# A change to a kernel

A Trainium2 kernel in raw Bass. Each change is traced through the code before it is run; then its result is given, and at the end why.

## The inputs

From the reference program:

~~~python
kernel_name = 'mk_gnn_resnorm_d4_gnn_r8_f6b61e'
~~~

The reference program's inputs, by name, type and shape:

~~~text
x: float32 [12500, 128]
src: int32 [200000]
dst: int32 [200000]
edge_type_200: int32 [200000]
L0_gnn_W: float32 [128, 128]
L1_gnn_W1r: float32 [128, 128]
L1_gnn_W1i: float32 [128, 128]
L1_gnn_b1r: float32 [128]
L1_gnn_b1i: float32 [128]
L1_gnn_t1r: float32 []
L1_gnn_t1i: float32 []
L1_gnn_eb1r: float32 [128]
L1_gnn_eb1i: float32 [128]
L1_gnn_W2r: float32 [128, 128]
L1_gnn_W2i: float32 [128, 128]
L1_gnn_b2r: float32 [128]
L1_gnn_b2i: float32 [128]
L1_gnn_t2r: float32 []
L1_gnn_t2i: float32 []
L1_gnn_eb2r: float32 [128]
L1_gnn_eb2i: float32 [128]
L2_gnn_emb_rel: float32 [200, 128]
L2_gnn_loop_weight: float32 [128, 128]
L2_gnn_attn_fc_w: float32 [128, 384]
L2_gnn_attn_fc2_w: float32 [1, 128]
L3_gnn_W1: float32 [128, 128]
L3_gnn_b1: float32 [128]
L3_gnn_W2: float32 [128, 128]
L3_gnn_b2: float32 [128]
~~~

## The kernel

This version passes the check below. Parts that the changes do not touch are left out, as marked.

~~~python
from contextlib import ExitStack
import numpy as np
import concourse.bass as bass
from concourse import mybir
F32 = mybir.dt.float32
BF16 = mybir.dt.bfloat16
I32 = mybir.dt.int32
U32 = mybir.dt.uint32
ALU = mybir.AluOpType
ACT = mybir.ActivationFunctionType
AX = mybir.AxisListType
P = 128
NODES, EDGES, D = 12500, 200000, 128
RELATIONS = 200
NODE_TILES = -(-NODES // P)
LAST_ROWS = NODES - (NODE_TILES - 1) * P
PADDED_NODES = NODE_TILES * P
EDGE_ROWS = -(-EDGES // P)
STEPS = EDGE_ROWS + NODE_TILES - 1
# ... lines 20 to 23 left out
DEG = 2 * EDGES // NODES
LANE = DEG * P
# ... lines 26 to 32 left out
PIECES = 3
AW = 136
A_DEN, A_NMAX, A_NORM, A_SDST = D, D + 1, D + 2, D + 2 + PIECES
GATHER_WORDS = 2048
GATHER_SLOTS = 14
STEP_SLOTS = 8
TILE_SLOTS = 8
FEW_SLOTS = 4
GATHER_LEAD = 4
T3W = 132
MASK = 2.0 ** 100
NO_MAX = 2.0 ** 80
EPS = 1e-5
ROOT = float(np.sqrt(np.float64(DEG)))
# ... lines 47 to 49 left out
N_LOADS = 3 + 9 + 3 + 5 + 2 + 2 + 4
TURN_BANKS = LANE // (4 * P)
# ... lines 52 to 57 stand in the diff
        self.sem, self.n = sem, 0
    def up(self):
        self.n += 1
        return 1
class Rings:
    def __init__(self, sems, passes):
        self.sems, self.slots, self.base = sems, {}, {}
        used = [0] * len(sems)
        for name, slots, gathers in passes:
            self.slots[name], self.base[name] = slots, list(used)
# ... lines 68 to 88 left out
def sort_table():
    table, buffer, done, turns, turned = [], 0, 0, 0, False
# ... lines 91 to 115 left out
    return table, buffer, done, turns
SORT, SORTED, SORT_DONE, SORT_TURNS = sort_table()
SORT_STAGES = len(SORT) + 1 + DEG // 4
# ... lines 119 to 122 left out
def program(nc, stack, a, out):
    def sb(name, shape, dt=F32):
# ... lines 125 to 133 stand in the diff
    edge_type = sb("edge_type", [P, STEP_COLS], BF16)
    tile_row = sb("tile_row", [1, STEP_COLS], I32)
    gather_ring = sb("gather_ring", [P, GATHER_WORDS])
    onehot = sb("onehot", [P, STEP_SLOTS, P])
    ident = sb("ident", [P, P])
# ... lines 139 to 141 left out
    iota_half = sb("iota_half", [P, P], BF16)
    norm_parts = sb("norm_parts", [P, NODE_TILES, 4], BF16)
    wide_few = sb("wide_few", [P, FEW_SLOTS, 2 * D])
    turned_few = sb("turned_few", [P, FEW_SLOTS, 2 * D])
    narrow_few = sb("narrow_few", [P, FEW_SLOTS, D])
    wide_many, turned_many, narrow_many = (
        keys[0][:, at * TILE_SLOTS * D:(at + n) * TILE_SLOTS * D].rearrange("p (s c) -> p s c", s=TILE_SLOTS)
        for at, n in ((0, 2), (2, 1), (3, 1)))
    small = sb("small", [P, TILE_SLOTS, 16])
# ... lines 151 to 158 left out
    b1 = sb("b1", [P, 2 * D])
    b2 = sb("b2", [P, 2 * D])
    eb1 = sb("eb1", [P, 2 * D])
# ... lines 162 to 165 left out
    inv_deg = sb("inv_deg", [P, NODE_TILES])
    norm_src = sb("norm_src", [P, NODE_TILES])
# ... lines 168 to 171 left out
    first_row = sb("first_row", [P, D])
    bank_all = [stack.enter_context(nc.psum_tensor(f"bank{i}", [P, 512], F32)) for i in range(8)]
# ... lines 174 to 180 stand in the diff
    def x_tile(t):
# ... lines 182 to 188 stand in the diff
    prep_products = sem("tensor_prep_products")
    prep_copies = sem("scalar_prep_copies")
    evolved = sem("scalar_evolution_steps")
    bounds_landed = sem("boundary_rows_landed")
    edges_landed = [sem(f"edge_rows_landed{i}") for i in range(2)]
# ... lines 194 to 200 stand in the diff
    step_summed = sem("step_summed")
    step_added = sem("step_added")
    sort_stepped = sem("sort_steps")
# ... lines 204 to 207 left out
    tile_a = sem("tile_first_product")
    tile_a_copied = sem("tile_first_copied")
    tile_b = sem("tile_second_product")
    tile_b_out = sem("tile_second_out")
    tile_c = sem("tile_third_product")
    tile_c_copied = sem("tile_third_copied")
    tile_d = sem("tile_fourth_product")
    tile_d_out = sem("tile_fourth_out")
    tile_end = sem("tile_vector_end")
    ln_in = sem("norm_input_made")
# ... lines 218 to 221 left out
    ln_out = sem("norm_result_made")
    row_stored = [sem(f"tile_row_stored{i}") for i in range(TILE_SLOTS)]
# ... lines 224 to 229 stand in the diff
    side_loaded = sem("side_src_loaded")
    parts_split = sem("norm_parts_split")
    score_steps = sem("score_split_steps")
# ... lines 233 to 252 left out
    def lap(stage, t):
        return stage * NODE_TILES + t + 1
# ... lines 255 to 314 left out
        for to, name in ((b1[:, 0:D], "L1_gnn_b1r"), (b1[:, D:], "L1_gnn_b1i"), (b2[:, 0:D], "L1_gnn_b2r"),
                         (b2[:, D:], "L1_gnn_b2i"), (eb1[:, 0:D], "L1_gnn_eb1r"), (eb1[:, D:], "L1_gnn_eb1i"),
                         (eb2[:, :], "L1_gnn_eb2r"), (l3b1[:, :], "L3_gnn_b1"), (l3b2[:, :], "L3_gnn_b2")):
# ... lines 318 to 339 left out
        e.iota(row_int, pattern=[[1, P]], base=0, channel_multiplier=0).then_inc(consts_made)
        e.iota(part_int, pattern=[[0, 1]], base=0, channel_multiplier=1).then_inc(consts_made)
        e.iota(j_part_int, pattern=[[P, STEP_GROUPS]], base=0, channel_multiplier=1).then_inc(consts_made)
        e.iota(s_int, pattern=[[1, STEP_COLS]], base=0, channel_multiplier=0).then_inc(consts_made)
# ... lines 344 to 432 left out
        A, B, Q, C, S, SA, CA, TMP, U, POS, NEG, K = range(12)
# ... lines 434 to 529 left out
        for source, rows, n in ((raw_w["L0_gnn_W"], P, 1), (raw_w["L1_gnn_W1r"], P, 1), (raw_w["L1_gnn_W1i"], P, 1),
                                (raw_w["L1_gnn_W2r"], P, 2), (raw_w["L1_gnn_W2i"], P, 2), (emb[0], P, 1),
                                (emb[1][0:REST, :], REST, 1)):
# ... lines 533 to 544 left out
        for rows, targets in ((P, ((w0T[:, :], 1.0),)), (P, ((w1T[:, 0:D], 1.0),)), (P, ((w1T[:, D:], 1.0),)),
                              (P, ((w2T_re[:, 0:D], 1.0), (w2T_im[:, D:], 1.0))),
                              (P, ((w2T_re[:, D:], 1.0), (w2T_im[:, 0:D], -1.0))),
                              (P, ((embT[:, 0:P], 1.0),)), (REST, ((embT[:, P:], 1.0),))):
# ... lines 549 to 568 left out
            e.wait_ge(prep_vector.sem, mark["rest", layer])
# ... lines 570 to 612 left out
    class Registers:
# ... lines 614 to 617 left out
        def parts(self, e, j, *columns):
# ... lines 619 to 621 left out
            scale, rows = (2, acc[:, :].bitcast(BF16)) if self.halves else (1, acc)
# ... lines 623 to 638 left out
    NBRS = SORT_DONE + 2
# ... lines 640 to 649 left out
                    e.wait_ge(prep_vector.sem, mark["keys"])
# ... lines 651 to 680 left out
    def sort_tensor(e):
# ... lines 682 to 695 left out
        for b in range(DEG // 4):
            e.wait_ge(sort_copied, TURN_BANKS * SORT_TURNS)
            e.wait_ge(sort_stepped, NBRS + max(0, b - 3))
            for i in range(4):
                e.transpose(tile_bank[b % 4][:, i * P:(i + 1) * P], by_slot[:, 4 * b + i, :],
                            ident[:, :]).then_inc(sort_turned)
            yield
    def sort_scalar(e):
        for what, b, _, buffer, done, turns, _ in SORT:
            if what == "turn":
                e.wait_ge(sort_stepped, done)
                e.wait_ge(sort_turned, 4 * (TURN_BANKS * turns + b + 1))
                e.activation(keys[1 - buffer][:, b * 4 * P:(b + 1) * 4 * P], tile_bank[b % 4][:, :],
                             ACT.Copy).then_inc(sort_copied)
# ... lines 710 to 715 stand in the diff
    def norm_aggr(e, stage, t, s):
        e.wait_ge(ln_stats, lap(stage, t))
        e.bn_aggr(small[:, s, 6:8], small[:, s, 0:6]).then_inc(ln_aggr)
    def norm_std(e, stage, t, s):
        e.wait_ge(ln_aggr, lap(stage, t))
        e.activation(small[:, s, 8:9], small[:, s, 7:8], ACT.Sqrt, bias=eps[:, :]).then_inc(ln_std)
    def norm_recip(e, stage, t, s):
        e.wait_ge(ln_std, lap(stage, t))
        e.reciprocal(small[:, s, 8:9], small[:, s, 8:9]).then_inc(ln_recip)
    def norm_out(e, stage, t, s, value, result):
        e.wait_ge(ln_recip, lap(stage, t))
        e.tensor_scalar(result, value, small[:, s, 6:7], small[:, s, 8:9], ALU.subtract, ALU.mult).then_inc(ln_out)
# ... lines 728 to 734 stand in the diff
            e.wait_ge(row_stored[s], stored(stage_tiles, t, slots))
# ... lines 736 to 738 left out
    def finish0_vector(e):
        degrees = acc[:, 0:NODE_TILES * AW].rearrange("p (t c) -> p t c", c=AW)[:, :, A_DEN]
# ... lines 741 to 743 left out
        e.reciprocal(inv_deg[:, :], norm_dst[:, :]).then_inc(deg_stepped)
# ... lines 745 to 747 left out
        for now in ends0():
# ... lines 749 to 762 left out
    def finish0_scalar(e):
        e.wait_ge(deg_stepped, 2)
        e.activation(norm_dst[:, :], norm_dst[:, :], ACT.Sqrt).then_inc(deg_rooted)
        for now in ends0():
# ... lines 767 to 772 left out
            if (t := due(now, 6, NODE_TILES, 2)) is not None:
                norm_std(e, 0, t, t % 8)
            if (t := due(now, 3, NODE_TILES, 2)) is not None:
                e.wait_ge(tile_b, t + 1)
                e.activation(narrow_many[:, t % 8, :], bank_all[t % 8][:, P:2 * P], ACT.Relu,
                             scale=inv_deg[:, t:t + 1]).then_inc(tile_b_out)
            if (t := due(now, 1, NODE_TILES, 2)) is not None:
                e.wait_ge(tile_a, t + 1)
                e.activation(turned_many[:, t % 8, 0:P], bank_all[t % 8][:, 0:P], ACT.Copy).then_inc(tile_a_copied)
# ... lines 782 to 787 stand in the diff
                e.matmul(bank_all[t % 8][:, 2 * P:], turned_many[:, t % 8, 0:P], w1T[:, :],
                         start=True, stop=True).then_inc(tile_d)
            if (t := due(now, 9, NODE_TILES, 2)) is not None:
                e.wait_ge(ln_out, lap(0, t))
                e.transpose(bank_all[t % 8][:, 0:P], x_tile(t), ident[:, :]).then_inc(tile_c)
            if (t := due(now, 2, NODE_TILES, 2)) is not None:
                e.wait_ge(tile_a_copied, t + 1)
                e.matmul(bank_all[t % 8][:, P:2 * P], turned_many[:, t % 8, 0:P], w0T[:, :],
                         start=True, stop=True).then_inc(tile_b)
# ... lines 797 to 804 left out
    def window_gpsimd(e, name, rows, width, lap_):
        slots = rings.slots[name]
        for i in range(NODE_TILES * DEG):
            t, k = divmod(i, DEG)
            if i >= slots:
                e.wait_ge(window_summed, lap_ * NODE_TILES * DEG + i - slots + 1)
            e.indirect_dma_start(ring_at(rings.slot(name, i), width, width), None, rows,
                                 bass.IndirectOffsetOnAxis(window_idx[:, k * NODE_TILES + t:k * NODE_TILES + t + 1], 0),
                                 bounds_check=rows.shape[0] - 1, oob_is_err=False).then_inc(
                rings.landed(name, i)[0], 16)
    def window_sum(e, name, width, i):
        t, k = divmod(i, DEG)
        e.wait_ge(*rings.landed(name, i))
        e.matmul(pass_bank[t % 2][:, 0:width], ident[:, :], ring_at(rings.slot(name, i), width, width),
                 start=(k == 0), stop=(k == DEG - 1)).then_inc(window_summed)
    def summed(lap_, t):
# ... lines 821 to 844 stand in the diff
            t, k = divmod(now, DEG)
            t -= 1
            if t < 0:
                yield
# ... lines 849 to 855 stand in the diff
                e.scalar_tensor_tensor(o, h, w[:, 0:1], eb1[:, :], ALU.mult, ALU.add).then_inc(mix_steps)
                e.wait_ge(mix_steps, steps + 1)
                e.scalar_tensor_tensor(o[:, re], h[:, im], w[:, 2:3], o[:, re], ALU.mult, ALU.add).then_inc(mix_steps)
                e.scalar_tensor_tensor(o[:, im], h[:, re], w[:, 1:2], o[:, im], ALU.mult, ALU.add).then_inc(mix_steps)
            if k == 2:
                e.wait_ge(window_summed, summed(0, t))
                e.wait_ge(mix_steps, steps + 3)
                e.scalar_tensor_tensor(o, sums[:, 0:2 * D], w[:, 3:4], o, ALU.mult, ALU.add).then_inc(mix_steps)
                e.wait_ge(mix_steps, steps + 4)
                e.scalar_tensor_tensor(o[:, re], sums[:, im], w[:, 5:6], o[:, re], ALU.mult, ALU.add).then_inc(mix_steps)
                e.scalar_tensor_tensor(o[:, im], sums[:, re], w[:, 4:5], o[:, im], ALU.mult, ALU.add).then_inc(mix_steps)
            if k == 6:
                e.wait_ge(tile_b, lap(1, t))
# ... lines 869 to 874 stand in the diff
                e.scalar_tensor_tensor(y, h[:, re], v[:, 3:4], y, ALU.mult, ALU.add).then_inc(ln_in)
                e.wait_ge(tile_d, lap(1, t))
# ... lines 877 to 882 stand in the diff
        e.wait_ge(tile_end, NODE_TILES)
        for now in range((NODE_TILES + 1) * DEG):
            t, k = divmod(now, DEG)
            if t < NODE_TILES:
                if k == 0 and t >= 2:
                    e.wait_ge(mix_steps, MIX * (t - 2) + 6)
                window_sum(e, "window1", 2 * D, now)
            t -= 1
            if t >= 0:
                s = t % 4
                bank, o = tile_bank[s], turned_few[:, s, :]
# ... lines 894 to 905 left out
        for now in range((NODE_TILES + 1) * DEG):
# ... lines 907 to 926 left out
    def hot_store(which, s):
        words = HIST_COLS * P // 2
        at = (2 * which + s) * words
# ... lines 930 to 992 left out
    def side_scalar(e):
# ... lines 994 to 996 left out
        e.activation(norm_src[:, :], norm_src[:, :], ACT.Sqrt).then_inc(side_rooted)
# ... lines 998 to 1000 left out
    def parts_vector(e):
        e.wait_ge(side_vector.sem, mark["side_end"])
        e.memset(norm_parts[:, :, :], 0.0).then_inc(parts_split)
# ... lines 1004 to 1104 stand in the diff
    edges_hot, nodes_hot = (keys[1][:, 3 * ring_words + i * ring_words // 2:][:, 0:ring_words // 2].bitcast(
        BF16).rearrange("p (s e) -> p s e", s=STEP_SLOTS) for i in range(2))
    ROW_COLS = T3W + 5
# ... lines 1108 to 1117 left out
        return bank_all[s][:, P:P + D + 1]
    def step_norms(s):
# ... lines 1120 to 1126 stand in the diff
            e.indirect_dma_start(ring_at(rings.slot("attention", j), ROW_COLS, T3W), None, attention_rows,
                                 bass.IndirectOffsetOnAxis(src_idx[:, j:j + 1], 0),
                                 bounds_check=PADDED_NODES - 1, oob_is_err=False).then_inc(
# ... lines 1130 to 1136 stand in the diff
                part, norms = late_regs.parts(e, j, (0, D + 1), (A_NORM, A_NORM + PIECES))
                e.wait_ge(a_summed, j + 1)
# ... lines 1139 to 1160 left out
            if (j := due(now, 4, STEPS, 2)) is not None:
                s = j % STEP_SLOTS
                l = step_small[:, s, 0:1]
                row = ring_at(rings.slot("attention", j), ROW_COLS, T3W)
# ... lines 1165 to 1176 left out
    def attention_tensor(e, regs):
        e.wait_ge(score_steps, ACC_READY)
        for now in steps_due():
            if (j := due(now, 14, STEPS, 2)) is not None:
                s = j % STEP_SLOTS
                row = ring_at(rings.slot("attention", j), ROW_COLS, T3W)
# ... lines 1183 to 1194 left out
            if (j := due(now, 3, STEPS, 2)) is not None:
                s = j % STEP_SLOTS
                parts = regs.parts(e, j, *((2 * A_SDST + i, 2 * A_SDST + i + 1) for i in range(PIECES)))
# ... lines 1198 to 1207 left out
        for now in steps_due():
# ... lines 1209 to 1232 left out
    def finish3_vector(e):
# ... lines 1234 to 1243 left out
        e.wait_ge(node_values, 3)
        e.scalar_tensor_tensor(conv_norm, conv_norm, 0.5 / MASK, norm_dst[:, :], ALU.mult, ALU.mult).then_inc(node_values)
# ... lines 1246 to 1251 stand in the diff
                if t == 0:
                    e.wait_ge(first_made, 3)
                e.wait_ge(ln_out, lap(2, t))
                e.scalar_tensor_tensor(v, first_row[:, :], conv_norm[:, t:t + 1], l3b1[:, :], ALU.mult,
                                       ALU.add).then_inc(tile_end)
            if (t := due(now, 6, NODE_TILES, 1)) is not None:
                norm_out(e, 2, t, t % 8, narrow_many[:, t % 8, :], x_tile(t))
# ... lines 1259 to 1262 left out
            if (t := due(now, 2, NODE_TILES, 1)) is not None:
                s = t % 8
                v, row = narrow_many[:, s, :], wide_many[:, s, 0:D]
# ... lines 1266 to 1272 stand in the diff
                    e.wait_ge(row_stored[t % 8], stored(STORES3, t - 8, 8))
                e.scalar_tensor_tensor(narrow_many[:, t % 8, :], acc_part(t, 0, D), inv_den[:, t:t + 1], x_tile(t),
                                       ALU.mult, ALU.add).then_inc(tile_d)
    own3 = [sem(f"attention_row_loaded{i}") for i in range(TILE_SLOTS)]
    def finish3_sync(e):
        e.wait_ge(node_values, 7)
        wait_stored(e, STORES2, 4)
        for t in range(NODE_TILES + 6):
            if t < NODE_TILES:
                if t >= 8:
                    e.wait_ge(row_stored[t % 8], stored(STORES3, t - 8, 8))
                e.dma_start(wide_many[:, t % 8, 0:D], attention_rows[tile_rows(t), 0:D]).then_inc(own3[t % 8], 16)
            if t >= 6:
                i = t - 6
                e.wait_ge(tile_d_out, lap(2, i))
                e.dma_start(conv_rows[tile_rows(i), :], narrow_many[:, i % 8, :]).then_inc(row_stored[i % 8], 16)
# ... lines 1289 to 1295 stand in the diff
        e.wait_ge(a_added, 2 * STEPS)
        e.transpose(bank_all[0][:, 0:P], x_tile(0), ident[:, :]).then_inc(first_turned)
        e.wait_ge(first_made, 2)
        e.matmul(bank_all[0][:, P:2 * P], turned_many[:, 0, 0:P], l3w1[:, :], start=True, stop=True).then_inc(first_turned)
    def finish3_scalar(e):
        for now in ends3(HOPS3):
            if (t := due(now, 8, NODE_TILES, 1)) is not None:
                v = narrow_many[:, t % 8, :]
                e.wait_ge(tile_end, lap(2, t))
# ... lines 1305 to 1315 left out
    def finish4_vector(e):
        e.wait_ge(step_added, 2 * STEPS)
        for now in ends3(HOPS4):
# ... lines 1319 to 1324 left out
            if (t := due(now, 4, NODE_TILES, 1)) is not None:
                s = t % 8
# ... lines 1327 to 1333 stand in the diff
                    e.wait_ge(row_stored[t], stored(STORES3, max(range(t, NODE_TILES, 8)), 8))
                else:
                    e.wait_ge(row_stored[t % 8], stored(STORES4, t - 8, 8))
                e.wait_ge(tile_b, lap(3, t))
                e.scalar_tensor_tensor(narrow_many[:, t % 8, :], bank_all[t % 8][:, P:2 * P], norm_dst[:, t:t + 1],
                                       l3b2[:, :], ALU.mult, ALU.add).then_inc(tile_end)
    def finish4_scalar(e):
        for now in ends3(HOPS4):
# ... lines 1342 to 1349 left out
        for now in ends3(HOPS4):
# ... lines 1351 to 1358 left out
    def finish4_sync(e):
        for t in range(NODE_TILES):
            n = P if t < NODE_TILES - 1 else LAST_ROWS
            e.wait_ge(ln_out, lap(3, t))
            e.dma_start(out[t * P:t * P + n, :], wide_many[0:n, t % 8, 0:D]).then_inc(row_stored[t % 8], 16)
        wait_stored(e, STORES4, 8)
    def vector(e):
        prep_vector_program(e)
        regs = Registers(e, "sum_tile")
        weave(sum_vector(e, "mean", 0, regs), sort_vector(e), STEPS, SORT_STAGES)
# ... lines 1369 to 1375 stand in the diff
        for _ in sum_vector(e, "conv", 1, regs):
            pass
        finish4_vector(e)
    def gpsimd(e):
# ... lines 1380 to 1382 left out
        e.wait_ge(step_added, STEPS)
# ... lines 1384 to 1391 stand in the diff
        e.wait_ge(ring_ones, 2 * GATHER_SLOTS)
        sum_gpsimd(e, "conv", conv_rows, 1)
    def tensor(e):
        prep_tensor_program(e)
        e.wait_ge(prep_vector.sem, mark["setup"])
# ... lines 1397 to 1402 stand in the diff
        for _ in sum_tensor(e, "conv", 1):
            pass
        finish4_tensor(e)
    def scalar(e):
# ... lines 1407 to 1410 left out
        weave(window1_scalar(e), side_scalar(e), NODE_TILES * DEG, SIDE_STEPS)
# ... lines 1412 to 1416 left out
        finish4_scalar(e)
# ... lines 1418 to 1423 stand in the diff
        finish3_sync(e)
# ... lines 1425 to 1436 left out
def kernel(**inputs):
# ... lines 1438 to 1442 left out
    rows = [np.concatenate([np.asarray(inputs[n]), np.full((fill,), v, np.int32)]).reshape(EDGE_ROWS, P)
# ... lines 1444 to 1452 left out
~~~

## The check

Each version is built for the chip and then run in the instruction-level simulator with its race detector on. The run must end, and the outputs must be finite and agree with the reference within bounds. A version can fail by a data race, a semaphore race, a deadlock, NaN or inf, wrong values, a read of memory that it has not written, or a refusal by the build. The simulator fills memory that was never written with NaN and refuses most reads of bytes that still belong to an earlier tile.

## Change 1, to the kernel above

~~~diff
--- before.py
+++ after.py
@@ -52,6 +52,13 @@
 HIST_COLS = 8
 HALF_LOAD = LOAD_COLS // 2
 HIST_GROUPS = HALF_LOAD // HIST_COLS
+ACC_WORDS = (NODE_TILES + 1) * AW
+SPLIT_COLS = 3 * D
+SPLIT_WORDS = NODE_TILES * SPLIT_COLS // 2
+COUNT_WORDS = PADDED_NODES // 2
+GROUPS = LANE // P
+GROUP_COLS = 4 * NODE_TILES
+HOT_GROUPS = 4
 SIDE_STEPS = LOAD_COLS // HIST_COLS + RELATIONS + 10
 class Tally:
     def __init__(self, sem):
@@ -125,9 +132,10 @@
         return stack.enter_context(nc.sbuf_tensor(name, shape, dt))
     def sem(name):
         return stack.enter_context(nc.semaphore(name))
-    x_all = sb("x_all", [P, NODE_TILES * D])
-    acc = sb("acc", [P, (NODE_TILES + 1) * AW])
-    keys = [sb("keys0", [P, LANE]), sb("keys1", [P, LANE])]
+    arena = sb("arena", [P, ACC_WORDS + NODE_TILES * D])
+    acc, x_all = arena[:, 0:ACC_WORDS], arena[:, ACC_WORDS:]
+    keys_all = sb("keys", [P, 2 * LANE])
+    keys = [keys_all[:, 0:LANE], keys_all[:, LANE:]]
     window_idx = sb("window_idx", [P, DEG * NODE_TILES], U32)
     src_idx = sb("src_idx", [P, STEP_COLS], U32)
     dst_local = sb("dst_local", [P, STEP_COLS])
@@ -174,7 +182,9 @@
     pass_bank, tile_bank = bank_all[0:4], bank_all[4:8]
     def table(name, width):
         return nc.dram_tensor(name, (PADDED_NODES, width), F32, kind="Internal").ap()
-    hidden1, hidden2 = table("hidden1", 2 * D), table("hidden2", D)
+    hidden1 = table("hidden1", 2 * D)
+    own_rows, loop_rows = table("own_rows", D), table("loop_rows", D)
+    nbr_rows = nc.dram_tensor("nbr_rows", (P, LANE), F32, kind="Internal").ap()
     attention_rows, conv_rows = table("attention_rows", T3W), table("conv_rows", D)
     def tile_rows(t, n=P):
         return slice(t * P, t * P + n)
@@ -182,7 +192,25 @@
         return x_all[:, t * D:(t + 1) * D]
     def acc_part(t, lo, hi):
         return acc[:, t * AW + lo:t * AW + hi]
-    acc_spare = acc[:, NODE_TILES * AW:NODE_TILES * AW + NODE_TILES]
+    split = arena[:, ACC_WORDS + NODE_TILES * D - SPLIT_WORDS:].bitcast(BF16).rearrange(
+        "p (t c) -> p t c", c=SPLIT_COLS)
+    counts = [a_[:, at:at + COUNT_WORDS].bitcast(BF16).rearrange("p (h w) -> p h w", w=P)
+              for a_, at in ((arena, 0), (keys_all, 2 * LANE - COUNT_WORDS))]
+    nbr_back = arena[:, 0:LANE]
+    entries = window_idx[:, :].bitcast(I32)
+    high_iota = b1[:, 0:GROUP_COLS // 2].bitcast(BF16)
+    high_iota_int = arena[:, LANE:LANE + GROUP_COLS].bitcast(I32)
+    quad_int = arena[:, LANE + GROUP_COLS:LANE + GROUP_COLS + 1].bitcast(I32)
+    quad_base = small[:, TILE_SLOTS - 1, 0:1]
+    digits = small[:, 4:6, :].rearrange("p s c -> p (s c)").bitcast(I32)
+    high_code = [eb1[:, i * GROUPS:(i + 1) * GROUPS] for i in range(2)]
+    low_code = [eb1[:, D + i * GROUPS // 2:D + (i + 1) * GROUPS // 2].bitcast(BF16) for i in range(2)]
+    low_hot = [onehot[:, 4 + 2 * i:6 + 2 * i, :].rearrange("p s e -> p (s e)").bitcast(BF16).rearrange(
+        "p (g e) -> p g e", e=P) for i in range(2)]
+    high_hot = [gather_ring[:, i * HOT_GROUPS * GROUP_COLS // 2:(i + 1) * HOT_GROUPS * GROUP_COLS // 2].bitcast(
+        BF16).rearrange("p (g e) -> p g e", e=GROUP_COLS) for i in range(2)]
+    own_few = onehot[:, 0:FEW_SLOTS, :]
+    score_all = inv_deg
     loaded = sem("inputs_loaded")
     consts_made = sem("pool_constants_made")
     prep_vector = Tally(sem("vector_prep_steps"))
@@ -194,7 +222,7 @@
     x_loaded = sem("x_loaded")
     gathered = [sem(f"gather_landed{i}") for i in range(GATHER_SLOTS)]
     rings = Rings(gathered, (("mean", GATHER_SLOTS, STEPS), ("window1", GATHER_WORDS // (2 * D), NODE_TILES * DEG),
-                             ("window2", GATHER_SLOTS, NODE_TILES * DEG), ("attention", GATHER_SLOTS, STEPS),
+                             ("attention", GATHER_SLOTS, STEPS),
                              ("conv", GATHER_SLOTS, STEPS)))
     ring_ones = sem("ring_ones_set")
     hot_made = sem("onehot_made")
@@ -224,6 +252,23 @@
     own_loaded = [sem(f"tile_row_loaded{i}") for i in range(FEW_SLOTS)]
     window_summed = sem("window_summed")
     mix_steps = sem("layer_mix_steps")
+    split_steps = sem("hidden2_split_steps")
+    own_saved = [sem(f"own_row_saved{i}") for i in range(FEW_SLOTS)]
+    own_back = [sem(f"own_row_back{i}") for i in range(FEW_SLOTS)]
+    loop_stored = [sem(f"loop_row_stored{i}") for i in range(FEW_SLOTS)]
+    nbrs_saved = sem("neighbours_saved")
+    nbrs_loaded = sem("neighbours_loaded")
+    codes_set = sem("pool_code_iotas")
+    codes_made = sem("vector_code_iotas")
+    nbrs_turned = sem("neighbours_turned")
+    nbrs_copied = sem("neighbours_copied")
+    digit_steps = sem("tile_digit_steps")
+    lows_made = sem("low_onehots_made")
+    highs_made = sem("high_onehots_made")
+    built = sem("count_groups_built")
+    counted = sem("count_groups_copied")
+    dense_done = sem("dense_tile_summed")
+    dense_added = sem("dense_tile_added")
     side_vector = Tally(sem("side_vector_steps"))
     side_counted = sem("side_degree_products")
     side_rooted = sem("side_degree_rooted")
@@ -710,6 +755,9 @@
             yield
         for _ in range(1 + DEG // 4):
             yield
+    def sort_sync(e):
+        e.wait_ge(sort_stepped, NBRS)
+        e.dma_start(nbr_rows[:, :], keys[1 - SORTED][:, :]).then_inc(nbrs_saved, 16)
     def norm_stats(e, stage, t, s, value):
         e.wait_ge(ln_in, lap(stage, t))
         e.bn_stats(small[:, s, 0:6], value).then_inc(ln_stats)
@@ -728,7 +776,7 @@
     def stored(stage_tiles, t, slots):
         before = sum(len(range(t % slots, NODE_TILES, n)) if t % slots < n else 0 for n in stage_tiles)
         return 16 * (before + t // slots + 1)
-    STORES0, STORES1, STORES2, STORES3, STORES4 = (), (8,), (8, 4), (8, 4, 4), (8, 4, 4, 8)
+    STORES0, STORES2, STORES3, STORES4 = (), (8,), (8, 4), (8, 4, 8)
     def wait_stored(e, stage_tiles, slots):
         for s in range(slots):
             t = max(range(s, NODE_TILES, slots))
@@ -782,6 +830,7 @@
     def finish0_tensor(e):
         e.wait_ge(step_added, STEPS)
         e.wait_ge(sort_stepped, SORT_END)
+        e.wait_ge(nbrs_saved, 16)
         for now in ends0():
             if (t := due(now, 11, NODE_TILES, 2)) is not None:
                 e.wait_ge(tile_c_copied, t + 1)
@@ -821,24 +870,24 @@
         return (lap_ * NODE_TILES + t + 1) * DEG
     re, im = slice(0, D), slice(D, 2 * D)
     MIX = 7
+    PIECE_STEPS = 5
     def window1_sync(e):
         wait_stored(e, STORES0, 8)
         for t in range(NODE_TILES):
             if t >= 4:
-                e.wait_ge(row_stored[t % 4], stored(STORES1, t - 4, 4))
-                e.wait_ge(tile_end, lap(1, t - 4))
+                e.wait_ge(split_steps, PIECE_STEPS * (t - 3))
             else:
                 e.wait_ge(deg_stepped, 3)
             e.dma_start(wide_few[:, t % 4, :], hidden1[tile_rows(t), :]).then_inc(own_loaded[t % 4], 16)
             if t == 0:
                 e.dma_start(side_raw, src_wide).then_inc(side_loaded, 16)
+                e.dma_start(nbr_back, nbr_rows[:, :]).then_inc(nbrs_loaded, 16)
             if t >= 1:
                 window1_store(e, t - 1)
         window1_store(e, NODE_TILES - 1)
     def window1_store(e, t):
-        e.wait_ge(mix_steps, MIX * (t + 1))
-        e.wait_ge(ln_in, lap(1, t))
-        e.dma_start(hidden2[tile_rows(t), :], narrow_few[:, t % 4, :]).then_inc(row_stored[t % 4], 16)
+        e.wait_ge(tile_end, lap(1, t))
+        e.dma_start(own_rows[tile_rows(t), :], own_few[:, t % 4, :]).then_inc(own_saved[t % 4], 16)
     def window1_vector(e):
         w, v = evo[0], evo[1]
         for now in range((NODE_TILES + 1) * DEG):
@@ -849,7 +898,7 @@
                 continue
             s = t % 4
             sums, bank, h, o = pass_bank[t % 2], tile_bank[s], wide_few[:, s, :], turned_few[:, s, :]
-            y, own = narrow_few[:, s, :], acc_part(t, 0, D)
+            y, own = narrow_few[:, s, :], own_few[:, s, :]
             steps = MIX * t
             if k == 1:
                 e.wait_ge(own_loaded[s], 16 * (t // 4 + 1))
@@ -869,6 +918,8 @@
                 e.tensor_tensor(h, bank[:, 2 * D:], b2[:, :], ALU.add).then_inc(tile_c_copied)
             if k == 8:
                 e.wait_ge(tile_b_out, lap(1, t))
+                if t >= 4:
+                    e.wait_ge(own_saved[s], 16 * (t // 4))
                 e.scalar_tensor_tensor(own, h[:, re], v[:, 0:1], x_tile(t), ALU.mult, ALU.add).then_inc(tile_d)
                 e.tensor_scalar(y, h[:, im], v[:, 5:6], None, ALU.mult).then_inc(mix_steps)
                 e.wait_ge(mix_steps, steps + 7)
@@ -877,6 +928,22 @@
                 e.scalar_tensor_tensor(own, h[:, im], v[:, 2:3], own, ALU.mult, ALU.add).then_inc(tile_c)
                 e.wait_ge(tile_c, lap(1, t))
                 e.tensor_tensor(own, own, eb2[:, :], ALU.add).then_inc(tile_end)
+            if k == 10:
+                e.wait_ge(ln_in, lap(1, t))
+                e.wait_ge(tile_end, lap(1, t))
+                e.tensor_copy(split[:, t, 0:D], y).then_inc(split_steps)
+            if k == 12:
+                e.wait_ge(split_steps, PIECE_STEPS * t + 1)
+                e.tensor_tensor(h[:, re], y, split[:, t, 0:D], ALU.subtract).then_inc(split_steps)
+            if k == 14:
+                e.wait_ge(split_steps, PIECE_STEPS * t + 2)
+                e.tensor_copy(split[:, t, D:2 * D], h[:, re]).then_inc(split_steps)
+            if k == 16:
+                e.wait_ge(split_steps, PIECE_STEPS * t + 3)
+                e.tensor_tensor(h[:, im], h[:, re], split[:, t, D:2 * D], ALU.subtract).then_inc(split_steps)
+            if k == 18:
+                e.wait_ge(split_steps, PIECE_STEPS * t + 4)
+                e.tensor_copy(split[:, t, 2 * D:], h[:, im]).then_inc(split_steps)
             yield
     def window1_tensor(e):
         e.wait_ge(deg_stepped, 3)
@@ -1004,101 +1071,224 @@
         e.wait_ge(parts_split, 1)
         e.tensor_copy(norm_parts[:, :, 0], norm_src[:, :]).then_inc(parts_split)
         e.wait_ge(parts_split, 2)
-        e.tensor_tensor(acc_spare, norm_src[:, :], norm_parts[:, :, 0], ALU.subtract).then_inc(parts_split)
+        e.tensor_tensor(inv_deg[:, :], norm_src[:, :], norm_parts[:, :, 0], ALU.subtract).then_inc(parts_split)
         e.wait_ge(parts_split, 3)
-        e.tensor_copy(norm_parts[:, :, 1], acc_spare).then_inc(parts_split)
+        e.tensor_copy(norm_parts[:, :, 1], inv_deg[:, :]).then_inc(parts_split)
         e.wait_ge(parts_split, 4)
-        e.tensor_tensor(acc_spare, acc_spare, norm_parts[:, :, 1], ALU.subtract).then_inc(parts_split)
+        e.tensor_tensor(inv_deg[:, :], inv_deg[:, :], norm_parts[:, :, 1], ALU.subtract).then_inc(parts_split)
         e.wait_ge(parts_split, 5)
-        e.tensor_copy(norm_parts[:, :, 2], acc_spare).then_inc(parts_split)
+        e.tensor_copy(norm_parts[:, :, 2], inv_deg[:, :]).then_inc(parts_split)
     PARTS = 6
-    SPLIT = 7
+    DENSE_LEAD = GROUPS + 2
+    HOT_AHEAD = DENSE_LEAD + HOT_GROUPS + 1
+    DIGITS = 4
+    ADDS = 3
+    WINDOW_GROUPS = NODE_TILES * GROUPS
+    count_bank = [pass_bank[2], pass_bank[3], tile_bank[0], tile_bank[1]]
+    end_bank = [tile_bank[2], tile_bank[3]]
+    turned_bank = [tile_bank[b % 4] for b in range(GROUPS // 4)]
+    def codes_gpsimd(e):
+        e.wait_ge(nbrs_loaded, 16)
+        e.iota(high_iota_int, pattern=[[1, GROUP_COLS]], base=-GROUP_COLS // 2, channel_multiplier=0).then_inc(codes_set)
+        e.iota(quad_int, pattern=[[0, 1]], base=0, channel_multiplier=1).then_inc(codes_set)
+    def codes_vector(e):
+        e.wait_ge(tile_end, lap(1, NODE_TILES - 1))
+        e.wait_ge(split_steps, PIECE_STEPS * NODE_TILES)
+        e.wait_ge(codes_set, 2)
+        e.tensor_copy(high_iota, high_iota_int).then_inc(codes_made)
+        e.tensor_scalar(quad_int, quad_int, 5, None, ALU.logical_shift_right).then_inc(codes_made)
+        e.wait_ge(codes_made, 2)
+        e.tensor_scalar(quad_base, quad_int, float(NODE_TILES), -float(GROUP_COLS // 2), ALU.mult,
+                        ALU.add).then_inc(codes_made)
+        to = entries.rearrange("p (t g) -> p g t", g=GROUPS)
+        e.wait_ge(window_summed, summed(0, NODE_TILES - 1))
+        for b in range(GROUPS // 4):
+            e.wait_ge(nbrs_turned, b + 1)
+            e.tensor_copy(to[:, 4 * b:4 * b + 4, :], turned_bank[b][:, :].rearrange(
+                "p (g t) -> p g t", g=4)[:, :, 0:NODE_TILES]).then_inc(nbrs_copied)
+        e.wait_ge(codes_made, 3)
+    def codes_tensor(e):
+        e.wait_ge(tile_end, lap(1, NODE_TILES - 1))
+        e.wait_ge(nbrs_loaded, 16)
+        for b in range(GROUPS // 4):
+            if b >= 4:
+                e.wait_ge(nbrs_copied, b - 3)
+            for i in range(3):
+                e.transpose(turned_bank[b][:, i * P:(i + 1) * P], nbr_back[:, (4 * b + i) * P:(4 * b + i + 1) * P],
+                            ident[:, :])
+            e.transpose(turned_bank[b][:, 3 * P:], nbr_back[:, (4 * b + 3) * P:(4 * b + 4) * P],
+                        ident[:, :]).then_inc(nbrs_turned)
+    def hot_vector(e, b):
+        t, g = divmod(b, GROUPS)
+        c, i = divmod(b, HOT_GROUPS)
+        if g == 0:
+            here = entries[:, t * GROUPS:(t + 1) * GROUPS]
+            if t >= 2:
+                e.wait_ge(highs_made, (t - 1) * GROUPS)
+                e.wait_ge(lows_made, (t - 1) * GROUPS // HOT_GROUPS)
+            e.tensor_scalar(digits, here, P - 1, None, ALU.bitwise_and).then_inc(digit_steps)
+            e.wait_ge(digit_steps, DIGITS * t + 1)
+            e.tensor_copy(low_code[t % 2], digits).then_inc(digit_steps)
+            e.wait_ge(digit_steps, DIGITS * t + 2)
+            e.tensor_scalar(digits, here, 7, None, ALU.logical_shift_right).then_inc(digit_steps)
+            e.wait_ge(digit_steps, DIGITS * t + 3)
+            e.tensor_scalar(high_code[t % 2], digits, quad_base, None, ALU.add).then_inc(digit_steps)
+            e.wait_ge(digit_steps, DIGITS * t + 4)
+        if i == 0:
+            if c >= 2:
+                e.wait_ge(built, HOT_GROUPS * (c - 1))
+            e.tensor_tensor(
+                low_hot[c % 2],
+                low_code[t % 2][:, g:g + HOT_GROUPS].rearrange("p (c o) -> p c o", o=1).to_broadcast([P, HOT_GROUPS, P]),
+                iota_half[:, :].rearrange("p (o w) -> p o w", o=1).to_broadcast([P, HOT_GROUPS, P]),
+                ALU.is_equal).then_inc(lows_made)
+        e.tensor_scalar(high_hot[c % 2][:, i, :], high_iota, high_code[t % 2][:, g:g + 1], None,
+                        ALU.is_equal).then_inc(highs_made)
     def window2_vector(e):
-        for now in range((NODE_TILES + 1) * DEG):
-            t, k = divmod(now, DEG)
+        for now in range(-HOT_AHEAD, (NODE_TILES + 1) * GROUPS):
+            if now + HOT_AHEAD < WINDOW_GROUPS:
+                hot_vector(e, now + HOT_AHEAD)
+            t, k = divmod(now, GROUPS)
             t -= 1
             if t < 0:
                 continue
             s = t % 4
-            sums, bank = pass_bank[t % 2], tile_bank[s]
+            sums, bank = pass_bank[t % 2], end_bank[t % 2]
             v, row = narrow_few[:, s, :], wide_few[:, s, :]
-            if k == 0:
-                e.wait_ge(window_summed, summed(1, t))
+            if k == 1:
+                e.wait_ge(dense_done, t + 1)
+                e.wait_ge(own_back[s], 16 * (t // 4 + 1))
                 if t >= 4:
                     e.wait_ge(row_stored[s], stored(STORES2, t - 4, 4))
                 else:
-                    e.wait_ge(tile_end, lap(1, NODE_TILES - 1))
-                    wait_stored(e, STORES1, 4)
+                    wait_stored(e, STORES0, 8)
                     e.wait_ge(parts_split, PARTS)
-                e.tensor_tensor(v, sums[:, 0:D], acc_part(t, 0, D), ALU.add).then_inc(ln_in)
-                e.wait_ge(ln_in, lap(2, t))
+                e.tensor_tensor(v, sums[:, 0:D], own_few[:, s, :], ALU.add).then_inc(dense_added)
+            if k == 2:
+                e.wait_ge(dense_added, ADDS * t + 1)
+                e.tensor_tensor(v, sums[:, D:2 * D], v, ALU.add).then_inc(dense_added)
+            if k == 3:
+                e.wait_ge(dense_added, ADDS * t + 2)
+                e.tensor_tensor(v, sums[:, 2 * D:3 * D], v, ALU.add).then_inc(dense_added)
+            if k == 4:
+                e.wait_ge(dense_added, ADDS * t + 3)
                 e.bn_stats(small[:, s, 0:6], v).then_inc(ln_stats)
-            if k == 1:
+            if k == 5:
                 norm_aggr(e, 1, t, s)
-            if k == 3:
+            if k == 7:
                 norm_recip(e, 1, t, s)
-            if k == 4:
+            if k == 8:
                 norm_out(e, 1, t, s, v, row[:, 0:D])
-            if k == 8:
+            if k == 14:
                 e.wait_ge(tile_b, lap(2, t))
+                if t >= 4:
+                    e.wait_ge(loop_stored[s], 16 * (t // 4))
                 e.memset(row[:, D:D + 1], 1.0).then_inc(tile_c)
                 e.tensor_copy(row[:, D + 1:D + 2], bank[:, P + D:P + D + 1]).then_inc(tile_c_copied)
                 e.tensor_copy(row[:, D + 2:T3W].bitcast(BF16), norm_parts[:, t, :]).then_inc(tile_d)
-                e.tensor_tensor(x_tile(t), row[:, 0:D], bank[:, P:P + D], ALU.add).then_inc(mix_steps)
-                steps = SPLIT * t
-                e.memset(acc_part(t, 0, AW), 0.0).then_inc(score_steps)
-                e.wait_ge(score_steps, steps + 1)
-                e.memset(acc_part(t, A_NMAX, A_NMAX + 1), NO_MAX).then_inc(score_steps)
-                score, rest = small[:, s, 9:10], small[:, s, 10:11]
-                parts = acc_part(t, A_SDST, A_SDST + 2).bitcast(BF16)
-                e.tensor_copy(score, bank[:, P + D + 1:P + D + 2]).then_inc(tile_d_out)
-                e.wait_ge(tile_d_out, lap(1, t))
-                e.wait_ge(score_steps, steps + 2)
-                e.tensor_copy(parts[:, 0:1], score).then_inc(score_steps)
-                e.wait_ge(score_steps, steps + 3)
-                e.tensor_tensor(rest, score, parts[:, 0:1], ALU.subtract).then_inc(score_steps)
-                e.wait_ge(score_steps, steps + 4)
-                e.tensor_copy(parts[:, 1:2], rest).then_inc(score_steps)
-                e.wait_ge(score_steps, steps + 5)
-                e.tensor_tensor(rest, rest, parts[:, 1:2], ALU.subtract).then_inc(score_steps)
-                e.wait_ge(score_steps, steps + 6)
-                e.tensor_copy(parts[:, 2:3], rest).then_inc(score_steps)
-        e.memset(acc_part(NODE_TILES, 0, AW), 0.0).then_inc(score_steps)
-    ACC_READY = SPLIT * NODE_TILES + 1
+                e.tensor_tensor(turned_few[:, s, P:], row[:, 0:D], bank[:, P:P + D], ALU.add).then_inc(mix_steps)
+                e.tensor_copy(score_all[:, t:t + 1], bank[:, P + D + 1:P + D + 2]).then_inc(tile_d_out)
     def window2_scalar(e):
-        for t in range(NODE_TILES):
-            s = t % 4
-            norm_std(e, 1, t, s)
-            e.wait_ge(tile_a, lap(2, t))
-            e.activation(turned_few[:, s, 0:P], tile_bank[s][:, 0:P], ACT.Copy).then_inc(tile_a_copied)
+        for now in range(-DENSE_LEAD, (NODE_TILES + 1) * GROUPS):
+            b = now + DENSE_LEAD - 1
+            if 0 <= b < WINDOW_GROUPS:
+                t, g = divmod(b, GROUPS)
+                if g == 0 and t >= 2:
+                    e.wait_ge(dense_done, t - 1)
+                if b == 0:
+                    e.wait_ge(nbrs_turned, GROUPS // 4)
+                e.wait_ge(built, b + 1)
+                e.activation(counts[t % 2].rearrange("p h w -> p w h")[:, 4 * g:4 * g + 4, :],
+                             count_bank[b % 4][:, 0:GROUP_COLS].rearrange("p (q h) -> p q h", q=4),
+                             ACT.Copy).then_inc(counted)
+            t, k = divmod(now, GROUPS)
+            t -= 1
+            if t >= 0:
+                if k == 6:
+                    norm_std(e, 1, t, t % 4)
+                if k == 11:
+                    e.wait_ge(tile_a, lap(2, t))
+                    e.activation(turned_few[:, t % 4, 0:P], end_bank[t % 2][:, 0:P], ACT.Copy).then_inc(tile_a_copied)
     def window2_tensor(e):
-        e.wait_ge(tile_end, lap(1, NODE_TILES - 1))
+        e.wait_ge(nbrs_copied, GROUPS // 4)
         e.wait_ge(side_vector.sem, mark["side_end"])
-        for now in range((NODE_TILES + 1) * DEG):
-            t, k = divmod(now, DEG)
-            if t < NODE_TILES:
-                if k == 0 and t >= 2:
-                    e.wait_ge(ln_in, lap(2, t - 2))
-                window_sum(e, "window2", D, now)
+        e.wait_ge(split_steps, PIECE_STEPS * NODE_TILES)
+        for now in range(-DENSE_LEAD, (NODE_TILES + 1) * GROUPS):
+            b = now + DENSE_LEAD
+            if b < WINDOW_GROUPS:
+                c, i = divmod(b, HOT_GROUPS)
+                if b >= 4:
+                    e.wait_ge(counted, b - 3)
+                e.wait_ge(lows_made, c + 1)
+                e.wait_ge(highs_made, b + 1)
+                e.matmul(count_bank[b % 4][:, 0:GROUP_COLS], low_hot[c % 2][:, i, :], high_hot[c % 2][:, i, :],
+                         start=True, stop=True).then_inc(built)
+            t, k = divmod(now, GROUPS)
+            if 0 <= t < NODE_TILES:
+                if k == 0:
+                    e.wait_ge(counted, (t + 1) * GROUPS)
+                    if t >= 2:
+                        e.wait_ge(dense_added, ADDS * (t - 1))
+                for h in range(k * NODE_TILES // GROUPS, (k + 1) * NODE_TILES // GROUPS):
+                    m = e.matmul(pass_bank[t % 2][:, 0:SPLIT_COLS], counts[t % 2][:, h, :], split[:, h, :],
+                                 start=(h == 0), stop=(h == NODE_TILES - 1))
+                    if h == NODE_TILES - 1:
+                        m.then_inc(dense_done)
             t -= 1
             if t >= 0:
                 s = t % 4
-                bank = tile_bank[s]
-                if k == 5:
+                bank = end_bank[t % 2]
+                if k == 10:
                     e.wait_ge(ln_out, lap(1, t))
-                    if t >= 4:
-                        e.wait_ge(score_steps, SPLIT * (t - 3))
+                    if t >= 2:
+                        e.wait_ge(tile_d_out, lap(1, t - 2))
+                        e.wait_ge(mix_steps, MIX * NODE_TILES + t - 1)
                     e.transpose(bank[:, 0:P], wide_few[:, s, 0:D], ident[:, :]).then_inc(tile_a)
-                if k == 7:
+                if k == 12:
                     e.wait_ge(tile_a_copied, lap(2, t))
                     e.matmul(bank[:, P:P + D + 2], turned_few[:, s, 0:P], loop_w[:, :],
                              start=True, stop=True).then_inc(tile_b)
     def window2_sync(e):
-        for t in range(NODE_TILES):
-            e.wait_ge(tile_c, lap(2, t))
-            e.wait_ge(tile_c_copied, lap(2, t))
-            e.wait_ge(tile_d, lap(2, t))
-            e.dma_start(attention_rows[tile_rows(t), :], wide_few[:, t % 4, 0:T3W]).then_inc(row_stored[t % 4], 16)
+        for t in range(-2, NODE_TILES):
+            i = t + 2
+            if i < NODE_TILES:
+                if i >= 4:
+                    e.wait_ge(dense_added, ADDS * (i - 4) + 1)
+                else:
+                    for s in range(FEW_SLOTS):
+                        e.wait_ge(own_saved[s], 16 * len(range(s, NODE_TILES, FEW_SLOTS)))
+                e.dma_start(own_few[:, i % 4, :], own_rows[tile_rows(i), :]).then_inc(own_back[i % 4], 16)
+            if t >= 0:
+                e.wait_ge(tile_c, lap(2, t))
+                e.wait_ge(tile_c_copied, lap(2, t))
+                e.wait_ge(tile_d, lap(2, t))
+                e.dma_start(attention_rows[tile_rows(t), :], wide_few[:, t % 4, 0:T3W]).then_inc(row_stored[t % 4], 16)
+                e.wait_ge(mix_steps, MIX * NODE_TILES + t + 1)
+                e.dma_start(loop_rows[tile_rows(t), :], turned_few[:, t % 4, P:]).then_inc(loop_stored[t % 4], 16)
+        e.wait_ge(dense_done, NODE_TILES)
+        for s in range(FEW_SLOTS):
+            e.wait_ge(loop_stored[s], 16 * len(range(s, NODE_TILES, FEW_SLOTS)))
+        e.dma_start(x_all.rearrange("p (t d) -> p t d", d=D),
+                    loop_rows.rearrange("(t p) d -> p t d", p=P)).then_inc(x_loaded, 16)
+    def sums_vector(e):
+        rows = acc.rearrange("p (t c) -> p t c", c=AW)[:, 0:NODE_TILES, :]
+        parts = acc.bitcast(BF16).rearrange("p (t c) -> p t c", c=2 * AW)[:, 0:NODE_TILES,
+                                                                          2 * A_SDST:2 * A_SDST + PIECES]
+        e.wait_ge(dense_done, NODE_TILES)
+        e.wait_ge(tile_d_out, lap(1, NODE_TILES - 1))
+        e.memset(acc, 0.0).then_inc(score_steps)
+        e.wait_ge(score_steps, 1)
+        e.memset(rows[:, :, A_NMAX:A_NMAX + 1], NO_MAX).then_inc(score_steps)
+        e.tensor_copy(parts[:, :, 0], score_all[:, :]).then_inc(score_steps)
+        e.wait_ge(score_steps, 3)
+        e.tensor_tensor(score_all[:, :], score_all[:, :], parts[:, :, 0], ALU.subtract).then_inc(score_steps)
+        e.wait_ge(score_steps, 4)
+        e.tensor_copy(parts[:, :, 1], score_all[:, :]).then_inc(score_steps)
+        e.wait_ge(score_steps, 5)
+        e.tensor_tensor(score_all[:, :], score_all[:, :], parts[:, :, 1], ALU.subtract).then_inc(score_steps)
+        e.wait_ge(score_steps, 6)
+        e.tensor_copy(parts[:, :, 2], score_all[:, :]).then_inc(score_steps)
+    ACC_READY = 7
     ring_words = STEP_SLOTS * P
     logit, weightT, weight = (keys[1][:, i * ring_words:(i + 1) * ring_words].rearrange(
         "p (s e) -> p s e", s=STEP_SLOTS) for i in range(3))
@@ -1120,7 +1310,7 @@
         return bank_all[s][:, P + D + 1:P + D + 1 + PIECES]
     def attention_gpsimd(e):
         wait_stored(e, STORES2, 4)
-        e.wait_ge(window_summed, summed(1, NODE_TILES - 1))
+        e.wait_ge(dense_done, NODE_TILES)
         for j in range(STEPS):
             if j >= GATHER_SLOTS:
                 e.wait_ge(a_summed, j - GATHER_SLOTS + 1)
@@ -1130,7 +1320,6 @@
                 rings.landed("attention", j)[0], 16)
     def attention_vector(e, regs, late_regs):
         e.wait_ge(score_steps, ACC_READY)
-        e.wait_ge(tile_b, lap(2, NODE_TILES - 1))
         for now in steps_due():
             if (j := due(now, 15, STEPS, 2)) is not None:
                 s = j % STEP_SLOTS
@@ -1246,6 +1435,7 @@
         e.wait_ge(node_values, 5)
         e.tensor_tensor(inv_den, inv_den, some_in, ALU.mult).then_inc(node_values)
         e.wait_ge(node_values, 7)
+        e.wait_ge(x_loaded, 48)
         for now in ends3(HOPS3):
             if (t := due(now, 7, NODE_TILES, 1)) is not None:
                 v = narrow_many[:, t % 8, :]
@@ -1266,7 +1456,7 @@
                 e.wait_ge(own3[s], 16 * (t // 8 + 1))
                 e.wait_ge(tile_d, lap(3, t))
                 e.scalar_tensor_tensor(v, row, alone[:, t:t + 1], v, ALU.mult, ALU.add).then_inc(ln_in)
-                e.wait_ge(ln_in, lap(3, t))
+                e.wait_ge(ln_in, lap(2, t))
                 e.bn_stats(small[:, s, 0:6], v).then_inc(ln_stats)
             if (t := due(now, 1, NODE_TILES, 1)) is not None:
                 if t >= 8:
@@ -1289,7 +1479,7 @@
     def finish3_gpsimd(e):
         e.wait_ge(a_kept, STEPS)
         for t in range(NODE_TILES):
-            e.wait_ge(ln_in, lap(3, t))
+            e.wait_ge(ln_in, lap(2, t))
             e.memset(acc_part(t, 0, A_DEN + 1), 0.0).then_inc(acc_cleared)
     def finish3_tensor(e):
         e.wait_ge(ln_out, lap(2, 0))
@@ -1327,7 +1517,7 @@
                 v = narrow_many[:, s, :]
                 e.wait_ge(tile_end, lap(3, t))
                 e.scalar_tensor_tensor(v, v, 0.0, x_tile(t), ALU.max, ALU.add).then_inc(ln_in)
-                e.wait_ge(ln_in, lap(4, t))
+                e.wait_ge(ln_in, lap(3, t))
                 e.bn_stats(small[:, s, 0:6], v).then_inc(ln_stats)
             if (t := due(now, 3, NODE_TILES, 1)) is not None:
                 if t < 8:
@@ -1369,7 +1559,9 @@
         finish0_vector(e)
         weave(window1_vector(e), side_vector_program(e), NODE_TILES * DEG, SIDE_STEPS)
         parts_vector(e)
+        codes_vector(e)
         window2_vector(e)
+        sums_vector(e)
         attention_vector(e, regs, Registers(e, "late_tile"))
         finish3_vector(e)
         e.wait_ge(acc_cleared, NODE_TILES)
@@ -1384,8 +1576,7 @@
         e.wait_ge(sort_stepped, SORT_END)
         wait_stored(e, STORES0, 8)
         window_gpsimd(e, "window1", hidden1, 2 * D, 0)
-        wait_stored(e, STORES1, 4)
-        window_gpsimd(e, "window2", hidden2, D, 1)
+        codes_gpsimd(e)
         attention_gpsimd(e)
         finish3_gpsimd(e)
         wait_stored(e, STORES3, 8)
@@ -1397,6 +1588,7 @@
         weave(sum_tensor(e, "mean", 0), sort_tensor(e), STEPS, SORT_STAGES)
         finish0_tensor(e)
         weave(window1_tensor(e), side_tensor(e), NODE_TILES * DEG, SIDE_STEPS)
+        codes_tensor(e)
         window2_tensor(e)
         attention_tensor(e, Registers(e, "dst_tile", True))
         finish3_tensor(e)
@@ -1418,6 +1610,7 @@
     def sync(e):
         load_program(e)
         x_program(e)
+        sort_sync(e)
         finish0_sync(e)
         window1_sync(e)
         window2_sync(e)
~~~

### Trace

1. Hunks in order.
 - Constants: ACC_WORDS = 99·136 = 13464, SPLIT_WORDS = 98·192 = 18816, COUNT_WORDS = 6272, GROUPS = 32, GROUP_COLS = 392.
 - `acc` and `x_all` become views of `arena`, and both `keys` become views of `keys_all`. New views are `split`, `counts`, `nbr_back`, `entries`, digit codes, one-hots, `own_few` and `score_all`.
 - hidden2 and ring pass window2 go. own_rows, loop_rows, nbr_rows and about 27 semaphores arrive.
 - `sort_sync` is added, the STORES tuples lose one stage, and finish0_tensor waits on `nbrs_saved`.
 - window1 saves `own` to DRAM and splits `y` into three bf16 pieces.
 - `parts_vector` uses `inv_deg` as spare.
 - codes_*, hot_vector, a dense window2 and `sums_vector` replace the second gather pass.
 - The ln_in laps of finish3 and finish4 drop by one, and finish3_vector waits `x_loaded` 48.

2. Does space grow? The arena has 13464+12544 = 26008 words, exactly the two old tensors. `keys` is still 8192 words, and everything else is a view. No SBUF grows. DRAM tables are small beside HBM.

3. Does `split` overwrite `x_tile` too early? Split starts at word 26008−18816 = 7192, so tile t ends at 7384+192t. x_tile(t+1) starts at 13592+128t. At t=0 this is 7384 against 13592. At t=50 it is 16984 against 19992. At t=96 it is 25816 against 25880. At t=97 it covers x_tile(97) itself, whose read at k==8 precedes the `tile_end` wait at k==10. Closed by arithmetic and by that wait.

4. Do the other arena views collide? nbr_back is 0..4096, the iotas are 4096..4489, counts[0] is 0..6272 and split begins at 7192. counts[0] is written by scalar only after `nbrs_turned` ≥ 8 and `built` ≥ 1. `built` needs `highs_made`, issued after codes_vector has waited `codes_made` 3, so nbr_back and both iotas have been consumed. counts[1] is keys_all 1920..8192. The side program's use of keys is unseen, but tensor waits `side_end` before any build. The nbr_back load follows `wait_stored(STORES0, 8)` and `deg_stepped` 3, so finish0 no longer reads acc. The old window1 wrote `own` over acc columns 0..D, so no live value remained in those.

5. Is window1's handshake right with its row_stored waits removed? Load t waits `PIECE_STEPS * (t - 3)`; t=4 gives 5, tile 0's five steps. `own` at t=4 waits own_saved 16; at t=97 it waits 16·24, the 24 earlier stores in slot 1. The store waits tile_end. `h[:, re]` is overwritten at k==12 after ln_in and tile_end, which cover its reads. Split steps wait 1, 2, 3 and 4 in turn. The Trainium skill's VectorE page says DRAIN does not make a same-engine read-after-write safe; each dependent pair here has a semaphore wait.

6. Do the small code views have dead owners? b1 serves finish0 and eb1 serves window1, and codes_vector waits window1's last `tile_end`. `digits` is small slots 4–5, quad_base is slot 7, and window2 uses slots 0–3. low_hot holds 256 words each in onehot slots 4–7, own_few slots 0–3. high_hot takes 1568 of 2048 ring words, after `window_summed` 3136. Attention gathers wait `dense_done` 98. Whether side code touches onehot slots 0–3 during window1 is in left-out lines.

7. Is the count algebra right? A nbr_back chunk of 128 columns is four nodes times 32 slots, and transposing puts the node within the group at p>>5 and the tile in the column. quad_base is 98·q−196, so high_code lies in −196..195, exact in bf16. Low digits are below 128. The product is 128×392 fp32, 1568 bytes, within a 2 KiB bank. Scalar scatters it to w = 4g+q for each h. The dense matmul uses counts[:, h, :] as lhsT with low digit as K, against split[:, h, :], 384 wide. Each h has K=128, and pieces are summed from three column ranges. Whether the lane is sorted node-major is unseen, but 4096 = 128·32 per tile fits it.

8. PSUM banks: turned_bank covers tile_bank 0–3, b≥4 waits `nbrs_copied` b−3, and builds wait 8. Count banks are pass 2–3 and tile 0–1, reused after `counted` b−3. Dense banks pass 0–1 wait `ADDS * (t - 1)`; t=2 waits 3, all adds of tile 0. End banks tile 2–3 wait tile_d_out and mix_steps of t−2, and the tile_b matmul waits tile_a_copied. Three of four transposes carry no increment; the Trainium skill's TensorE page says matmuls complete in program order, so the last one's increment covers them.

9. Can the three leads deadlock? Tensor at now builds now+34, scalar copies now+33, vector makes now+39. For chunk c vector at 4c−39 needs built 4c−4, whose last is b=4c−5, built at tensor now 4c−39. Tensor before that needs vector tile work at earlier nows (k==8 for its k==10). Scalar at b=32t waits dense_done t−1 at now=32(t−1)−1; tensor finishes tile t−2 at that same now, needing counted for groups copied earlier. Builds there reach b=32t+1 and need counted 32t−2, already met. For t=97 the pattern is the same, with hot guarded by WINDOW_GROUPS. No cycle.

10. Window2 buffers: own_few reload i waits `ADDS * (i - 4) + 1`; i=4 waits 1, tile 0's first add. row reuse waits STORES2 = (8,), matching the removed window1 stores. turned_few upper half waits loop_stored 16·(t//4). Code reuse waits highs_made and lows_made of t−2. All match.

11. Counters: ln_in gets laps 0, 1, then finish3 as 2 and finish4 as 3, as edited. mix_steps adds one per tile in window2, as before. tile_d_out, tile_c and tile_d keep one per tile. score_steps totals 1+1+1+1+1+1+1 = 7 = ACC_READY. The acc memset waits dense_done, and includes the padding row.

12. x_all is reloaded after dense_done and every loop_stored; finish3_vector waits 48, which assumes two earlier DMAs in x_program (unseen). Padding rows of `split` enter every product, so NaN there would spread by 0·NaN. Attention's one-hot matmuls over acc rows already multiply padding by zero, which suggests finite rows.

13. The riskiest new access is split over arena words still holding x tiles, closed by 25816 < 25880 and the tile_end wait. Residual doubt lies in the x_loaded base, the side program's buffers and the neighbour layout. The forecast is a pass.

Verdict before the run: it passes the check (chance of passing: 79 in 100).

### Result

The version failed with a data race.

~~~text
RaceCondition: Single-core race (core 0)
READ(window_idx) without proper synchronization with prior op WRITE(window_idx) which is DVE instruction #5558, but this READ is only synchronized with DVE instructions through #5557.
Prior Instruction I-22884 : DVE TensorCopy wait:S[neighbours_turned]>=5 out=[dt.int32@window_idx_set+16:[[3136, 128], [1, 4], [32, 98]]] in=[dt.float32@bank4_set:[[512, 128], [128, 4], [1, 98]]]  update:S[neighbours_copied]++1
Current Instruction I-22892 : DVE TensorScalarPtr wait:S[vector_code_iotas]>=3 out=[dt.int32@small_set+64:[[128, 128], [1, 32]]] in=[dt.int32@window_idx_set:[[3136, 128], [1, 32]], 127] op0=AluOpType.bitwise_and reverse0=False op1=AluOpType.bypass reverse1=False apply_transpose=False is_tensor_scalar_addr=False is_scalar_tensor_tensor=False is_tensor_tensor_scan=False negate_second_output=False  update:S[tile_digit_steps]++1
~~~

## Why change 1 failed

Another version passed the same check. Against the failing version:

~~~diff
--- before.py
+++ after.py
@@ -1107,6 +1107,7 @@
             e.tensor_copy(to[:, 4 * b:4 * b + 4, :], turned_bank[b][:, :].rearrange(
                 "p (g t) -> p g t", g=4)[:, :, 0:NODE_TILES]).then_inc(nbrs_copied)
         e.wait_ge(codes_made, 3)
+        e.wait_ge(nbrs_copied, GROUPS // 4)
     def codes_tensor(e):
         e.wait_ge(tile_end, lap(1, NODE_TILES - 1))
         e.wait_ge(nbrs_loaded, 16)
~~~

`codes_vector` writes `entries`, a view of `window_idx`, with eight `tensor_copy` instructions on the Vector engine. Each ends in `.then_inc(nbrs_copied)`. The function then waits only `e.wait_ge(codes_made, 3)`, which counts the `high_iota` copy, the `quad_int` shift and `quad_base`, not these eight copies.

The next Vector instruction is the first in `hot_vector`: `e.tensor_scalar(digits, here, P - 1, None, ALU.bitwise_and)`, with `here = entries[:, 0:32]`. Its only wait is `vector_code_iotas` >= 3. Every copy writes four of those 32 columns per tile. The copy the message names has offset 16, so b = 4, columns 16 to 19 of each tile. `nbrs_copied` is waited on only by `codes_tensor` (up to 4) and `window2_tensor` (8). The 5th increment is therefore seen by no Vector wait before the read. The reported pair is exactly that.

The added `e.wait_ge(nbrs_copied, GROUPS // 4)` makes Vector wait for all eight copies before any digit read. It is a cure, since it orders the real write before the read.

The rule comes from the message and the VectorE page, which measures a same-engine read-after-write without a semaphore as stale near the writer's tail, and says one intervening op removes it. The last copy, b = 7, directly precedes the read of columns 28 to 31, with no op between. It walks the 98 tiles innermost, so tile 0's entry in column 31 is element 294 of 392, outside the last 32 or so that the page measured stale. Whether a chip would read stale digits here was not run.

The trace in hindsight. Step 5 cited the right rule but applied it only to window1's split chain. Step 4 looked at this very spot and judged only arena lifetimes: "highs_made, issued after codes_vector has waited `codes_made` 3, so nbr_back and both iotas have been consumed". That conclusion holds: the transposes are what read nbr_back, codes_vector waits `nbrs_turned` 8 before it reaches that point, and scalar waits it too, while `codes_made` 3 covers the iotas. It says nothing about `entries`, whose copies increment `nbrs_copied`.

No step followed `entries` from its writer to `here`. Listing the waits between the last `.then_inc(nbrs_copied)` and `tensor_scalar(digits, here, ...)` shows one, on another semaphore. Step 8 treated `nbrs_copied` only as a Tensor-side wait.

Step 9 holds: for now=32(t−1)−1, b = now+34 = 32t+1 needs counted b−3 = 32t−2, whose last copy is b=32t−3, before scalar's dense_done wait at b=32t. Step 12 argued finite padding from old attention behaviour rather than from the printed code; the pass of the repaired version covers the simulator only.

To carry over, when a new Vector write and its Vector reader sit in adjacent functions, find the semaphore the writer increments and check that a Vector wait on it, or another wait or an explicit drain that implies the write is complete, precedes the first read; a wait on a neighbouring semaphore that does not imply this does not count.
